# A change to a kernel

A Trainium2 kernel in Tile for eight cores. Each change is traced through the code before it is run; then its result is given, and at the end why.

## The inputs

From the reference program:

~~~python
kernel_name = 'mk_decoder_postln_d1_seqx_r8_ff77a2'
~~~

The reference program's inputs, by name, type and shape, before any split over the cores:

~~~text
x: bfloat16 [128, 64, 128]
ctx_1024: bfloat16 [128, 64, 128]
L0_attn_W_in: bfloat16 [384, 128]
L0_attn_W_out: bfloat16 [128, 128]
L0_attn_ln_g: bfloat16 [128]
L0_attn_ln_b: bfloat16 [128]
L0_xattn_ln1_g: bfloat16 [128]
L0_xattn_ln1_b: bfloat16 [128]
L0_xattn_ln2_g: bfloat16 [128]
L0_xattn_ln2_b: bfloat16 [128]
L0_xattn_Wq: bfloat16 [128, 1024]
L0_xattn_Wkv: bfloat16 [128, 2048]
L0_xattn_Wo: bfloat16 [1024, 128]
L0_ffn_W1: bfloat16 [8, 128, 512]
L0_ffn_b1: bfloat16 [8, 512]
L0_ffn_W2: bfloat16 [8, 512, 128]
L0_ffn_b2: bfloat16 [8, 128]
L0_ffn_Wg: bfloat16 [128, 8]
L0_ffn_bg: bfloat16 [8]
~~~

## The kernel

This version passes the check below.

~~~python
import numpy as np
import ml_dtypes
from concourse import bass, mybir
FP = mybir.dt.float32
BF = mybir.dt.bfloat16
AF = mybir.ActivationFunctionType
ALU = mybir.AluOpType
AX = mybir.AxisListType
LAG = 5
EARLY = 3
M1 = -1.0
NT = 8
EPS = 1e-5
SAFE = float(2.0 ** 64)
V_ON_DVE = (1, 3)
SPLIT = ((1, 6), (1, 7))
BLOCKS = [(0, 4), (4, 4)]
def input_shard_spec():
    ax = ("core_a", "core_b", "hbm")
    return {"x": (ax, None, None), "ctx_1024": (ax, None, None)}
def kernel(tc, ins, outs):
    with tc.nc.allow_low_precision(reason="bf16 matmul operands"):
        _body(tc, ins, outs)
def _tables():
    inv = 1.0 / 10000.0 ** (np.arange(0, 64, 2, dtype=np.float32) / 64)
    fr = np.arange(64, dtype=np.float32)[:, None] * inv[None, :]
    fr = np.repeat(fr, 2, axis=-1)
    sg = np.tile(np.array([-1.0, 1.0], np.float32), 32)
    cs = np.concatenate([np.cos(fr), np.sin(fr) * sg], axis=1)
    cs = np.concatenate([cs, cs], axis=0)
    blk = np.kron(np.eye(2), np.ones((64, 64)))
    eye = np.eye(128)
    return np.concatenate([eye, 2 * eye, blk, cs], axis=1).astype(ml_dtypes.bfloat16)
def _sel():
    s = np.zeros((16, 16, 128), np.float32)
    for j in range(16):
        s[j, j, :] = 1.0
    return s.reshape(16, 2048).astype(ml_dtypes.bfloat16)
def _body(tc, ins, outs):
    nc = tc.nc
    V, S, G, T = nc.vector, nc.scalar, nc.gpsimd, nc.tensor
    tab_d = nc.inline_tensor(_tables(), name="tab_const")
    sel_d = nc.inline_tensor(_sel(), name="sel_const")
    with (
        tc.sbuf_pool(name="const", bufs=1) as cp,
        tc.sbuf_pool(name="w2", bufs=2) as wp,
        tc.sbuf_pool(name="w3", bufs=3) as wp3,
        tc.sbuf_pool(name="w6", bufs=6) as wp6,
        tc.psum_pool(name="pb", bufs=4) as pb,
        tc.psum_pool(name="pm", bufs=4) as pm,
    ):
        whole = tc.block(schedule_with_timeline_sim=True)
        whole.__enter__()
        xv = ins["x"].rearrange("b s d -> (b s) d").rearrange("(t p) d -> p t d", p=128)
        cv = ins["ctx_1024"].rearrange("b s d -> (b s) d").rearrange("(t p) d -> p t d", p=128)
        X = cp.tile([128, NT, 128], BF, name="X")
        C = cp.tile([128, NT, 128], BF, name="C")
        tab = cp.tile([128, 512], BF, name="tab")
        win = cp.tile([128, 3, 128], BF, name="win")
        vecA = cp.tile([2, 128], BF, name="vecA")
        vecB = cp.tile([4, 128], BF, name="vecB")
        wq = cp.tile([128, 1024], BF, name="wq")
        wkv = cp.tile([128, 2048], BF, name="wkv")
        wout = cp.tile([128, 128], BF, name="wout")
        nc.sync.dma_start(out=X[:, 0:2, :], in_=xv[:, 0:2, :])
        nc.sync.dma_start(out=tab[:], in_=tab_d[:, :])
        nc.sync.dma_start(out=win[:], in_=ins["L0_attn_W_in"].rearrange("(c p) d -> p c d", p=128))
        for i, n in enumerate(["L0_attn_ln_g", "L0_attn_ln_b"]):
            nc.sync.dma_start(out=vecA[i:i + 1, :], in_=ins[n][:].unsqueeze(0))
        nc.sync.dma_start(out=C[:, 0:2, :], in_=cv[:, 0:2, :])
        nc.sync.dma_start(out=wq[:], in_=ins["L0_xattn_Wq"][:, :])
        nc.sync.dma_start(out=wkv[:, 0:1024], in_=ins["L0_xattn_Wkv"][:, 0:1024])
        nc.sync.dma_start(out=wout[:], in_=ins["L0_attn_W_out"][:, :])
        for i, n in enumerate(["L0_xattn_ln1_g", "L0_xattn_ln1_b", "L0_xattn_ln2_g", "L0_xattn_ln2_b"]):
            nc.sync.dma_start(out=vecB[i:i + 1, :], in_=ins[n][:].unsqueeze(0))
        nc.sync.dma_start(out=X[:, 2:4, :], in_=xv[:, 2:4, :])
        nc.sync.dma_start(out=C[:, 2:4, :], in_=cv[:, 2:4, :])
        nc.sync.dma_start(out=wkv[:, 1024:2048], in_=ins["L0_xattn_Wkv"][:, 1024:2048])
        nc.sync.dma_start(out=X[:, 4:8, :], in_=xv[:, 4:8, :])
        nc.sync.dma_start(out=C[:, 4:8, :], in_=cv[:, 4:8, :])
        wo = cp.tile([128, 8, 128], BF, name="wo")
        nc.sync.dma_start(out=wo[:], in_=ins["L0_xattn_Wo"].rearrange("(p c) d -> p c d", c=8))
        wg = cp.tile([128, 8], BF, name="wg")
        nc.sync.dma_start(out=wg[:], in_=ins["L0_ffn_Wg"][:, :])
        bg = cp.tile([128, 8], BF, name="bg")
        nc.sync.dma_start(out=bg[:], in_=ins["L0_ffn_bg"][:].unsqueeze(0).to_broadcast([128, 8]))
        b2 = cp.tile([128, 128], BF, name="b2")
        nc.gpsimd.memset(b2[:], 0.0)
        nc.sync.dma_start(out=b2[0:8, :], in_=ins["L0_ffn_b2"][:, :])
        gTs = {}
        for k in (0, 1, "r"):
            gTs[k] = cp.tile([128, 4, 128], BF, name=f"gT{k}")
            nc.gpsimd.memset(gTs[k][:], 0.0)
        b1r = cp.tile([8, 512], BF, name="b1r")
        nc.sync.dma_start(out=b1r[:], in_=ins["L0_ffn_b1"][:, :])
        w1 = cp.tile([128, 8, 512], BF, name="w1")
        nc.sync.dma_start(out=w1[:], in_=ins["L0_ffn_W1"].rearrange("e d f -> d e f"))
        w2 = cp.tile([128, 8, 4, 128], BF, name="w2")
        nc.sync.dma_start(out=w2[:], in_=ins["L0_ffn_W2"].rearrange("e (p c) d -> p e c d", c=4))
        sel = cp.tile([16, 16, 128], BF, name="sel")
        nc.sync.dma_start(out=sel[:].rearrange("p a b -> p (a b)"), in_=sel_d[:, :])
        idn, idn2, blk = tab[:, 0:128], tab[:, 128:256], tab[:, 256:384]
        cos, sin = tab[:, 384:448], tab[:, 448:512]
        nh = cp.tile([128, 16], FP, name="nh")
        V.memset(nh[:], -0.5)
        ones = cp.tile([128, 128], BF, name="ones")
        V.memset(ones[:], 1.0)
        NV = 8
        Vt = cp.tile([128, NV, 16, 66], BF, name="Vt")
        V.memset(Vt[:, :, :, 64:66], 1.0)
        X2T = cp.tile([128, NT * 128], BF, name="X2T")
        warm = cp.tile([128, 1], FP, name="warm")
        S.activation(warm[:], nh[:, 0:1], AF.Exp)
        def rstd(out, var, n, eps=EPS):
            ve = wp6.tile([128, 16], FP, name="ve")
            V.tensor_scalar(ve[:, 0:n], var, scalar1=eps, scalar2=None, op0=ALU.add)
            G.tensor_tensor(out, ve[:, 0:n], nh[:, 0:n], op=ALU.pow)
        col = cp.tile([128, 6], FP, name="col")
        winT = cp.tile([128, 384], BF, name="winT")
        woutT = cp.tile([128, 128], BF, name="woutT")
        KVT = cp.tile([128, 16, 128], BF, name="KVT")
        X1 = cp.tile([128, NT, 128], BF, name="X1")
        Mt = cp.tile([128, 16, 128], BF, name="Mt")
        def stats(src, n):
            mv = wp6.tile([128, 4, 2], FP, name="mv")
            for i in range(n):
                st = wp6.tile([128, 6], FP, name="st")
                V.bn_stats(st[:], src(i))
                V.bn_aggr(mv[:, i, :], st[:])
            return mv
        def lnapply(eng, out, src, mean, rs):
            eng.tensor_scalar(out, src, scalar1=mean, scalar2=rs, op0=ALU.subtract, op1=ALU.mult)
        def vec_cols(v, i0, n):
            pv = pm.tile([128, 8], BF, name="m")
            T.transpose(pv[:, 0:n], v[:], idn[0:n, 0:n])
            V.tensor_copy(col[:, i0:i0 + n], pv[:, 0:n])
        def win_prep():
            pw = pm.tile([128, 512], BF, name="m")
            for c in range(3):
                T.transpose(pw[:, c * 128:(c + 1) * 128], win[:, c, :], idn)
            V.tensor_copy(winT[:], pw[:, 0:384])
        def wout_prep():
            pw2 = pm.tile([128, 128], BF, name="m")
            T.transpose(pw2[:], wout[:], idn)
            S.copy(woutT[:], pw2[:])
        ops = []
        def us(x):
            return (x - 22.4) / 1.5
        def at(when, fn):
            ops.append((when, len(ops), fn))
        class Rec:
            pass
        def stage1(t0, n, early, plan):
            r = Rec()
            def s_x():
                r.mv = stats(lambda i: X[:, t0 + i, :], n)
                r.rs = wp.tile([128, 2], FP, name="rsx")
                rstd(r.rs[:, 0:n], r.mv[:, 0:n, 1], n)
            def s_c():
                r.mc = stats(lambda i: C[:, t0 + i, :], n)
                r.rc = wp.tile([128, 2], FP, name="rsc")
                rstd(r.rc[:, 0:n], r.mc[:, 0:n, 1], n)
            def s_zx():
                r.z = wp.tile([128, n, 128], BF, name=f"zx{n}")
                for i in range(n):
                    lnapply(V if early else G, r.z[:, i, :], X[:, t0 + i, :], r.mv[:, i, 0:1], r.rs[:, i:i + 1])
            def s_zc():
                r.zc = wp.tile([128, n, 128], BF, name=f"zc{n}")
                for i in range(n):
                    lnapply(V if early else G, r.zc[:, i, :], C[:, t0 + i, :], r.mc[:, i, 0:1], r.rc[:, i:i + 1])
            def s_xt():
                p = pm.tile([128, n, 128], BF, name="m")
                for i in range(n):
                    T.transpose(p[:, i, :], r.z[:, i, :], idn)
                r.xnT = wp.tile([128, n, 128], BF, name=f"xnT{n}")
                S.activation(r.xnT[:], p[:], AF.Identity, scale=col[:, 0:1], bias=col[:, 1:2])
                r.qkv = wp.tile([128, n, 384], BF, name=f"qkv{n}")
                r.ss = wp.tile([128, 2, n], FP, name=f"ss{n}")
                r.rn = wp.tile([128, 2, n], FP, name=f"rn{n}")
            def s_ct():
                pc = pm.tile([128, n, 128], BF, name="m")
                for i in range(n):
                    T.transpose(pc[:, i, :], r.zc[:, i, :], idn)
                S.activation(KVT[:, 2 * t0:2 * t0 + 2 * n, 0:64], pc[:].rearrange("p t (b k) -> p (t b) k", b=2), AF.Identity, scale=col[:, 2:3], bias=col[:, 3:4])
            def s_qkv(i):
                pq = pb.tile([128, 512], FP, name="b")
                T.matmul(pq[:, 0:384], lhsT=r.xnT[:, i, :], rhs=winT[:], start=True, stop=True)
                S.copy(r.qkv[:, i, :], pq[:, 0:384])
            def s_ss(i):
                for j in range(2):
                    sq = wp.tile([128, 128], BF, name="sq")
                    hv = r.qkv[:, i, j * 128:(j + 1) * 128]
                    V.tensor_tensor_reduce(out=sq[:], in0=hv, in1=hv, op0=ALU.mult, op1=ALU.add, scale=1.0, scalar=1e-6, accum_out=r.ss[:, j, i:i + 1])
            def s_rn():
                G.tensor_tensor(r.rn[:].rearrange("p j i -> p (j i)"), r.ss[:].rearrange("p j i -> p (j i)"), nh[:, 0:2 * n], op=ALU.pow)
            def s_rot():
                qk4 = r.qkv[:, :, 0:256].rearrange("p t (q r) -> p t q r", q=2)[:, :, :, 0:64]
                t2 = wp.tile([128, n, 2, 64], BF, name=f"t2{n}")
                E = V
                sn2 = sin.rearrange("p (i two) -> p i two", two=2)
                src = qk4.rearrange("p t q (i two) -> p t q i two", two=2)
                dst = t2[:].rearrange("p t q (i two) -> p t q i two", two=2)
                for o in range(2):
                    E.tensor_tensor(dst[:, :, :, :, o], src[:, :, :, :, 1 - o], sn2[:, :, o].unsqueeze(1).unsqueeze(1).to_broadcast([128, n, 2, 32]), op=ALU.mult)
                E.tensor_tensor(qk4, qk4, cos.unsqueeze(1).unsqueeze(1).to_broadcast([128, n, 2, 64]), op=ALU.mult)
                E.tensor_tensor(qk4, qk4, t2[:], op=ALU.add)
            def s_kv():
                r.kvp = wp.tile([128, n, 128], BF, name=f"kvp{n}")
                for i in range(n):
                    V.scalar_tensor_tensor(r.kvp[:, i, :], in0=r.qkv[:, i, 128:256], scalar=r.rn[:, 1, i:i + 1], in1=r.qkv[:, i, 256:384], op0=ALU.mult, op1=ALU.mult)
            def s_pa():
                r.pa = pm.tile([128, n, 128], FP, name="m")
                T.matmul(r.pa[:].rearrange("p a b -> p (a b)"), lhsT=blk, rhs=r.kvp[:].rearrange("p a b -> p (a b)"), start=True, stop=True)
                r.y = wp.tile([128, n, 128], BF, name=f"y{n}")
                for i in range(n):
                    V.scalar_tensor_tensor(r.y[:, i, :], in0=r.qkv[:, i, 0:128], scalar=r.rn[:, 0, i:i + 1], in1=r.pa[:, i, :], op0=ALU.mult, op1=ALU.mult)
            def s_yt():
                py = pm.tile([128, n, 128], BF, name="m")
                for i in range(n):
                    T.transpose(py[:, i, :], r.y[:, i, :], idn)
                r.yT = wp.tile([128, n, 128], BF, name=f"yT{n}")
                S.copy(r.yT[:], py[:])
            def s_u():
                r.pu = pm.tile([128, n, 128], FP, name="m")
                for i in range(n):
                    T.matmul(r.pu[:, i, :], lhsT=r.yT[:, i, :], rhs=woutT[:], start=True, stop=False)
                    T.matmul(r.pu[:, i, :], lhsT=idn2, rhs=X[:, t0 + i, :], start=False, stop=True)
                r.mu = stats(lambda i: r.pu[:, i, :], n)
                ve2 = wp.tile([128, 2, n], FP, name=f"ve2{n}")
                V.tensor_scalar(ve2[:, 0, :], r.mu[:, 0:n, 1], scalar1=EPS, scalar2=None, op0=ALU.add)
                V.tensor_scalar(ve2[:, 1, :], r.mu[:, 0:n, 1], scalar1=1.0 + EPS, scalar2=EPS * EPS, op0=ALU.mult, op1=ALU.add)
                r.rs2 = wp.tile([128, 2, n], FP, name=f"rs2{n}")
                r.cc = wp.tile([128, n], FP, name=f"cc{n}")
                r.ve2 = ve2
                G.tensor_tensor(r.rs2[:, 1, :], ve2[:, 1, :], nh[:, 0:n], op=ALU.pow)
            def s_zl():
                r.zl = wp.tile([128, n, 128], BF, name=f"zl{n}")
                for i in range(n):
                    lnapply(V, r.zl[:, i, :], r.pu[:, i, :], r.mu[:, i, 0:1], r.rs2[:, 1, i:i + 1])
            def s_lt():
                pl = pm.tile([128, n, 128], BF, name="m")
                for i in range(n):
                    T.transpose(pl[:, i, :], r.zl[:, i, :], idn)
                S.activation(KVT[:, 2 * t0:2 * t0 + 2 * n, 64:128], pl[:].rearrange("p t (b k) -> p (t b) k", b=2), AF.Identity, scale=col[:, 4:5], bias=col[:, 5:6])
            def s_x1():
                G.tensor_tensor(r.rs2[:, 0, :], r.ve2[:, 0, :], nh[:, 0:n], op=ALU.pow)
                G.tensor_tensor(r.cc[:], r.rs2[:, 0, :], r.rs2[:, 1, :], op=ALU.mult)
                G.tensor_tensor(r.cc[:], r.cc[:], r.ve2[:, 1, :], op=ALU.mult)
                for i in range(n):
                    G.tensor_scalar(X1[:, t0 + i, :], r.zl[:, i, :], scalar1=r.cc[:, i:i + 1], scalar2=None, op0=ALU.mult)
            fns = dict(x=s_x, c=s_c, zx=s_zx, zc=s_zc, xt=s_xt, ct=s_ct, q0=lambda: s_qkv(0), q1=lambda: s_qkv(1), s0=lambda: s_ss(0), s1=lambda: s_ss(1),
                       rn=s_rn, rot=s_rot, kv=s_kv, pa=s_pa, yt=s_yt, u=s_u, zl=s_zl, lt=s_lt, x1=s_x1)
            for (when, k) in plan:
                at(when, fns[k])
        qT = cp.tile([128, 8, 128], BF, name="qT")
        kT = cp.tile([128, 8, 128], BF, name="kT")
        def wm_t(src, dst, half):
            p = pm.tile([128, 4, 128], BF, name="m")
            for c in range(4):
                cc = 4 * half + c
                T.transpose(p[:, c, :], src[:, cc * 128:(cc + 1) * 128], idn)
            S.copy(dst[:, 4 * half:4 * half + 4, :], p[:])
        def wm_m(half):
            mv = Mt[:].rearrange("p (c two) d -> p c two d", two=2)
            pe = pb.tile([128, 4, 128], FP, name="b")
            pd = pb.tile([128, 4, 128], FP, name="b")
            for k in range(4):
                c = 4 * half + k
                T.matmul(pe[:, k, :], lhsT=qT[0:64, c, :], rhs=kT[0:64, c, :], start=True, stop=True)
                T.matmul(pd[:, k, :], lhsT=qT[64:128, c, :], rhs=kT[64:128, c, :], start=True, stop=True)
            S.copy(mv[:, 4 * half:4 * half + 4, 0, :], pe[:])
            S.copy(mv[:, 4 * half:4 * half + 4, 1, :], pd[:])
        X2 = cp.tile([128, NT, 128], BF, name="X2")
        gates = cp.tile([128, NT, 8], FP, name="gates")
        acc = cp.tile([128, NT, 128], FP, name="acc")
        tiles = {}
        rall = cp.tile([128, NT, 16], FP, name="rall")
        def a_init(t):
            st = Rec()
            st.QK = wp3.tile([128, 2, 16, 64], BF, name="QK")
            tiles[t] = st
            st.vs = t
            st.kv = KVT[:, 2 * t:2 * t + 2, :]
            st.x1, st.x2, st.x2T = X1[:, t, :], X2[:, t, :], X2T[:, t * 128:(t + 1) * 128]
        redo = Rec()
        redo.on = False
        def big(shape, dt):
            return pm.tile(shape, dt, name="m") if redo.on else pb.tile(shape, dt, name="b")
        def a_qk(t, i):
            st = tiles[t]
            lT = st.kv[:, :, 64:128]
            p = big([128, 4, 128], FP)
            for h in range(4):
                T.matmul(p[:, h, :], lhsT=Mt[:, i * 4 + h, :], rhs=lT, start=True, stop=True)
            S.copy(st.QK[:, :, i * 4:i * 4 + 4, :].rearrange("p b h q -> p h b q"), p[:].rearrange("p h (b q) -> p h b q", b=2))
        def a_v(t, i):
            b, n = i // 2, i % 2
            vs = (2 * tiles[t].vs + b) % NV
            p = big([128, 512], FP)
            T.matmul(p[:], lhsT=tiles[t].kv[:, b, :], rhs=wkv[:, 1024 + n * 512:1024 + (n + 1) * 512], start=True, stop=True)
            dst = Vt[:, vs, 8 * n:8 * n + 8, 0:64]
            src = p[:].rearrange("p (h d) -> p h d", h=8)
            if i in V_ON_DVE:
                V.tensor_copy(dst, src)
            else:
                S.copy(dst, src)
        def a_max(t, i):
            st = tiles[t]
            if i == 0:
                st.mx = wp3.tile([128, 16], FP, name="mx")
            p = big([128, 4, 128], FP)
            for b in range(2):
                for k in range(2):
                    T.matmul(p[:, b * 2 + k, :], lhsT=st.QK[:, b, 4 * i + 2 * k:4 * i + 2 * k + 2, :], rhs=st.kv[:, b, :], start=True, stop=True)
            V.reduce_max(st.mx[:, 4 * i:4 * i + 4], p[:], axis=AX.X)
        def a_maxT(t):
            st = tiles[t]
            nm = wp.tile([128, 16], BF, name="nm")
            V.tensor_scalar(nm[:], st.mx[:], scalar1=-1.0, scalar2=None, op0=ALU.mult)
            p = pm.tile([16, 128], BF, name="m")
            T.transpose(p[:], nm[:], idn)
            st.mT = wp3.tile([16, 128], BF, name="mT")
            V.tensor_copy(st.mT[:], p[:])
        def b_s(t, i, tm=False):
            st = tiles[t]
            if i == 0:
                st.PT = wp.tile([128, 4, 2, 4, 64], BF, name="PT")
                st.On = wp.tile([128, 16, 64], BF, name="On")
            p = big([128, 2, 4, 64], FP)
            for b in range(2):
                T.matmul(p[:, b], lhsT=st.kv[:, b, :], rhs=st.QK[:, b, 4 * i:4 * i + 4, :], start=True, stop=not tm)
                if tm:
                    for k in range(2):
                        T.matmul(p[:, b, 2 * k:2 * k + 2, :], lhsT=sel[:, i * 4 + b * 2 + k, :], rhs=st.mT[:], start=False, stop=(k == 1))
            S.activation(st.PT[:, i].rearrange("p b h q -> p (b h q)"), p[:].rearrange("p b h q -> p (b h q)"), AF.Exp, scale=0.125)
        def b_o(t, i0, tm=False):
            st = tiles[t]
            ps = {}
            for i in (i0, i0 + 1):
                ps[i] = pm.tile([128, 4, 66], FP, name="m")
                for h in range(4):
                    for b in range(2):
                        T.matmul(ps[i][64 * b:64 * b + 64, h, 0:65], lhsT=st.PT[:, i, b, h, :], rhs=Vt[:, (2 * st.vs + b) % NV, 4 * i + h, 0:65], start=True, stop=True)
            for i in (i0, i0 + 1):
                r = wp.tile([128, 4], FP, name="r")[:] if tm else rall[:, t, 4 * i:4 * i + 4]
                V.reciprocal(r, ps[i][:, :, 64])
                V.tensor_tensor(st.On[:, 4 * i:4 * i + 4, :], ps[i][:, :, 0:64], r.unsqueeze(2).to_broadcast([128, 4, 64]), op=ALU.mult)
        def c_piece(t, i):
            st = tiles[t]
            if i == 0:
                pt = pm.tile([128, 8, 128], BF, name="m")
                Of = st.On[:].rearrange("p h d -> p (h d)").rearrange("p (j c) -> p c j", c=8)
                for c in range(8):
                    T.transpose(pt[:, c, :], Of[:, c, :], idn)
                st.OT = wp.tile([128, 8, 128], BF, name="OT")
                V.tensor_copy(st.OT[:], pt[:])
            elif i == 1:
                st.pu = pm.tile([128, 128], FP, name="m")
                for c in range(8):
                    T.matmul(st.pu[:], lhsT=st.OT[:, c, :], rhs=wo[:, c, :], start=(c == 0), stop=False)
                T.matmul(st.pu[:], lhsT=idn, rhs=st.x1, start=False, stop=True)
                st.mv = stats(lambda _: st.pu[:], 1)
                st.rs = wp.tile([128, 1], FP, name="rso")
                rstd(st.rs[:], st.mv[:, 0, 1:2], 1)
            elif i == 2:
                lnapply(V, st.x2, st.pu[:], st.mv[:, 0, 0:1], st.rs[:])
            else:
                p2 = pm.tile([128, 128], BF, name="m")
                T.transpose(p2[:], st.x2, idn)
                V.tensor_copy(st.x2T, p2[:])
        views = {}
        for bi, (t0, nb) in enumerate(BLOCKS):
            views[bi] = (X2T[:, t0 * 128:(t0 + nb) * 128], gates[:, t0:t0 + nb, :], acc[:, t0:t0 + nb, :])
        def toks(bi, w):
            return views[bi][0].rearrange("p (j w) -> p w j", w=4)[:, w, :]
        rts = {}
        def r_logits(bi):
            nb = 4
            rt = rts[bi] = Rec()
            pg = pm.tile([128, 4, 8], FP, name="m")
            for w in range(nb):
                T.matmul(pg[:, w, :], lhsT=toks(bi, w), rhs=wg[:], start=True, stop=True)
            lg = rt.lg = wp.tile([128, 4, 8], FP, name="lg")
            V.tensor_tensor(lg[:, 0:nb, :], pg[:, 0:nb, :], bg[:].unsqueeze(1).to_broadcast([128, nb, 8]), op=ALU.add)
            m8 = rt.m8 = wp.tile([128, 4, 8], FP, name="m8")
            for w in range(nb):
                V.max(out=m8[:, w, :], in_=lg[:, w, :])
            df = wp.tile([128, 4], FP, name="df")
            V.tensor_tensor(df[:, 0:nb], m8[:, 0:nb, 0], m8[:, 0:nb, 1], op=ALU.subtract)
            th = rt.th = wp.tile([128, 4], FP, name="th")
            S.activation(th[:, 0:nb], df[:, 0:nb], AF.Tanh, scale=0.5)
        def r_gates(bi):
            nb = 4
            rt = rts[bi]
            lg, m8, th = rt.lg, rt.m8, rt.th
            g2 = wp.tile([128, 4], FP, name="g2")
            V.tensor_scalar(g2[:, 0:nb], th[:, 0:nb], scalar1=-0.5, scalar2=0.5, op0=ALU.mult, op1=ALU.add)
            eq = wp.tile([128, 4, 8], FP, name="eq")
            ge = wp.tile([128, 4, 8], FP, name="ge")
            def bc(ap):
                return ap.unsqueeze(2).to_broadcast([128, nb, 8])
            V.tensor_tensor(eq[:, 0:nb], lg[:, 0:nb], bc(m8[:, 0:nb, 0]), op=ALU.is_equal)
            V.tensor_tensor(ge[:, 0:nb], lg[:, 0:nb], bc(m8[:, 0:nb, 1]), op=ALU.is_ge)
            V.tensor_tensor(eq[:, 0:nb], eq[:, 0:nb], bc(th[:, 0:nb]), op=ALU.mult)
            V.tensor_tensor(eq[:, 0:nb], eq[:, 0:nb], bc(g2[:, 0:nb]), op=ALU.add)
            V.tensor_tensor(views[bi][1], eq[:, 0:nb], ge[:, 0:nb], op=ALU.mult)
            gb = rt.gb = wp.tile([128, 4, 8], BF, name="gb")
            V.tensor_copy(gb[:, 0:nb], views[bi][1])
        def r_gt(bi):
            nb = 4
            rt = rts[bi]
            gb = rt.gb
            pgt = pm.tile([8, 4, 128], BF, name="m")
            for w in range(nb):
                T.transpose(pgt[:, w, :], gb[:, w, :], idn)
            rt.gT = gTs[bi]
            V.tensor_copy(rt.gT[0:8], pgt[:])
        def r_acc(bi):
            nb = 4
            gT = rts[bi].gT
            pz = pm.tile([128, 4, 128], FP, name="m")
            for w in range(nb):
                T.matmul(pz[:, w, :], lhsT=gT[:, w, :], rhs=b2[:], start=True, stop=False)
                T.matmul(pz[:, w, :], lhsT=toks(bi, w), rhs=idn, start=False, stop=True)
            V.tensor_copy(views[bi][2], pz[:, 0:nb])
        hs = {}
        early = {}
        def f_early(c, again=False):
            p = early[1, 0, c] if again else pb.tile([128, 512], FP, name="b")
            early[1, 0, c] = p
            T.matmul(p[:], lhsT=w1[:, 0, :].rearrange("p (j c) -> p c j", c=4)[:, c, :], rhs=X2T[:, 512:1024], start=True, stop=True)
        def f_h(bi, e, c):
            t0, nb = BLOCKS[bi]
            n = nb * 128
            if c == 0 and (bi, e) not in hs:
                hs[bi, e] = wp3.tile([128, 4, 512], BF, name="hT")
            w1e = w1[:, e, :].rearrange("p (j c) -> p c j", c=4)
            p = early.get((bi, e, c))
            if p is None:
                p = pb.tile([128, 512], FP, name="b")
                T.matmul(p[:, 0:n], lhsT=w1e[:, c, :], rhs=X2T[:, t0 * 128:t0 * 128 + n], start=True, stop=True)
            S.activation(hs[bi, e][:, c, 0:n], p[:, 0:n], AF.Gelu, bias=b1c[:, c, e:e + 1])
        def f_half(e, c, half):
            t0, nb = BLOCKS[1]
            if (c, half) == (0, 0):
                hs[1, e] = wp3.tile([128, 4, 512], BF, name="hT")
            p = pb.tile([128, 512], FP, name="b")
            xs = X2T[:, t0 * 128:(t0 + nb) * 128].rearrange("p (j w) -> p j w", w=4)[:, :, 2 * half:2 * half + 2]
            T.matmul(p[:, 0:256], lhsT=w1[:, e, :].rearrange("p (j c) -> p c j", c=4)[:, c, :], rhs=xs, start=True, stop=True)
            S.activation(hs[1, e][:, c, 256 * half:256 * half + 256], p[:, 0:256], AF.Gelu, bias=b1c[:, c, e:e + 1])
        def f_y(bi, e, w):
            t0, nb = BLOCKS[bi]
            n = nb * 128
            py = pm.tile([128, 1, 128], FP, name="m")
            hv = hs[bi, e][:, :, 0:n].rearrange("p c (j w) -> p c w j", w=nb)
            if (bi, e) in SPLIT:
                hv = hs[bi, e][:].rearrange("p c (a j w) -> p c a w j", a=2, w=2)[:, :, w // 2]
            for c in range(4):
                T.matmul(py[:, 0, :], lhsT=hv[:, c, w % 2 if (bi, e) in SPLIT else w, :], rhs=w2[:, e, c, :], start=(c == 0), stop=(c == 3))
            t = t0 + w
            V.scalar_tensor_tensor(acc[:, t, :], in0=py[:, 0, :], scalar=gates[:, t, e:e + 1], in1=acc[:, t, :], op0=ALU.mult, op1=ALU.add)
        of = outs[0].rearrange("(r b) s d -> r (b s) d", r=8)
        fin = {}
        def f_stat(t):
            fin[t] = stats(lambda i: acc[:, t, :], 1)
        def f_norm(bi, w0, n):
            t0, nb = BLOCKS[bi]
            rs = wp3.tile([128, 4], FP, name="rsf")
            ve = wp6.tile([128, 16], FP, name="ve")
            for i in range(n):
                V.tensor_scalar(ve[:, i:i + 1], fin[t0 + w0 + i][:, 0, 1:2], scalar1=EPS, scalar2=None, op0=ALU.add)
            G.tensor_tensor(rs[:, 0:n], ve[:, 0:n], nh[:, 0:n], op=ALU.pow)
            X3 = cp.tile([128, n, 128], BF, name=f"X3_{bi}_{w0}")
            for i in range(n):
                t = t0 + w0 + i
                lnapply(V, X3[:, i, :], acc[:, t, :], fin[t][:, 0, 0:1], rs[:, i:i + 1])
            every = cp.tile([128, 8, n, 128], BF, name=f"every{bi}_{w0}")
            with tc.collective(replica_groups=[list(range(8))], shared_outs=[every[:]], sems=1) as cc:
                (recv,) = cc.sems
                inc = cc.remote_dma_broadcast_einops(every[:], X3[:], remote_sem=recv, repeat="R p t f -> S p R t f")
                cc.wait_inc(recv, inc, acquire=[every[:]])
            dst = of[:, t0 * 128:(t0 + nb) * 128, :].rearrange("r (p w) d -> p r w d", w=nb)[:, :, w0:w0 + n, :].rearrange("p r w d -> p r (w d)")
            nc.sync.dma_start(out=dst, in_=every[:].rearrange("p r w d -> p r (w d)"))
        epsc = cp.tile([128, 1], FP, name="epsc")
        V.memset(epsc[:], EPS)
        tl = Rec()
        tl.mv, tl.rs, tl.x3, tl.ev = {}, {}, {}, {}
        def t_table():
            tl.warm = cp.tile([128, 1], FP, name="warm2")
            S.activation(tl.warm[:], hs[1, 7][:, 3, 0:1], AF.Sqrt, scale=0.0, bias=epsc[:])
        def t_stat(w0):
            t0 = BLOCKS[1][0]
            tl.mv[w0] = stats(lambda i: acc[:, t0 + w0 + i, :], 2)
        def t_rs(w0):
            mv = tl.mv[w0]
            tl.rs[w0] = rs = wp.tile([128, 4], FP, name="rst")
            if w0 == 0:
                rstd(rs[:, 0:2], mv[:, 0:2, 1], 2)
                return
            sd = wp.tile([128, 2], FP, name="sd")
            S.activation(sd[:], mv[:, 0:2, 1], AF.Sqrt, bias=epsc[:])
            V.reciprocal(rs[:, 0:2], sd[:])
        def t_apply(w0):
            t0 = BLOCKS[1][0]
            mv, rs = tl.mv[w0], tl.rs[w0]
            tl.x3[w0] = X3 = cp.tile([128, 2, 128], BF, name=f"X3_t{w0}")
            lnapply(V, X3[:, 0, :], acc[:, t0 + w0, :], mv[:, 0, 0:1], rs[:, 0:1])
            lnapply(V, X3[:, 1, :], acc[:, t0 + w0 + 1, :], mv[:, 1, 0:1], rs[:, 1:2])
        def t_send():
            t0, nb = BLOCKS[1]
            ev = [cp.tile([128, 8, 2, 128], BF, name=f"every_t{w0}") for w0 in (0, 2)]
            with tc.collective(replica_groups=[list(range(8))], shared_outs=[e[:] for e in ev], sems=2) as cc:
                incs = [cc.remote_dma_broadcast_einops(ev[k][:], tl.x3[2 * k][:], remote_sem=cc.sems[k], repeat="R p t f -> S p R t f") for k in range(2)]
                for k in range(2):
                    cc.wait_inc(cc.sems[k], incs[k], acquire=[ev[k][:]])
            for k in range(2):
                dst = of[:, t0 * 128:(t0 + nb) * 128, :].rearrange("r (p w) d -> p r w d", w=nb)[:, :, 2 * k:2 * k + 2, :].rearrange("p r w d -> p r (w d)")
                nc.sync.dma_start(out=dst, in_=ev[k][:].rearrange("p r w d -> p r (w d)"))
        b1c = cp.tile([128, 4, 8], FP, name="b1c")
        def bias1():
            p = pm.tile([128, 4, 8], BF, name="m")
            b1v = b1r[:].rearrange("e (p c) -> e c p", c=4)
            for c in range(4):
                T.transpose(p[:, c, :], b1v[:, c, :], idn[0:8, 0:8])
            V.tensor_copy(b1c[:], p[:])
        flag = Rec()
        def f_flag():
            ra = rall[:].rearrange("p t h -> p (t h)")
            ex = wp.tile([128, 2], FP, name="ex")
            V.reduce_max(ex[:, 0:1], ra, axis=AX.X)
            V.tensor_reduce(ex[:, 1:2], ra, axis=AX.X, op=ALU.min)
            bad = wp.tile([128, 2], BF, name="bad")
            V.tensor_scalar(bad[:, 0:1], ex[:, 0:1], scalar1=SAFE, scalar2=None, op0=ALU.is_gt)
            V.tensor_scalar(bad[:, 1:2], ex[:, 1:2], scalar1=1.0 / SAFE, scalar2=None, op0=ALU.is_lt)
            pf = pm.tile([1, 2], FP, name="m")
            T.matmul(pf[:], lhsT=ones[:, 0:1], rhs=bad[:], start=True, stop=True)
            fl = cp.tile([1, 2], FP, name="fl")
            V.tensor_copy(fl[:], pf[:])
            flag.t = cp.tile([1, 1], mybir.dt.int32, name="fli")
            V.tensor_tensor(flag.t[:], fl[:, 0:1], fl[:, 1:2], op=ALU.add)
        def f_flag_load():
            flag.v = nc.values_load(flag.t[:], min_val=0, max_val=256)
        def f_redo(pending):
            with tc.If(flag.v != 0):
                redo.on = True
                with tc.For_i(0, NT) as j:
                    a_init(0)
                    st = tiles[0]
                    kvl = wp.tile([128, 2, 128], BF, name="kvl")
                    xl = wp.tile([128, 3, 128], BF, name="xl")
                    V.tensor_copy(kvl[:], KVT[:, bass.ds(j * 2, 2), :])
                    V.tensor_copy(xl[:, 0:1, :], X1[:, bass.ds(j, 1), :])
                    st.kv = kvl[:]
                    st.x1, st.x2, st.x2T = xl[:, 0, :], xl[:, 1, :], xl[:, 2, :]
                    for i in range(4):
                        a_qk(0, i)
                        a_v(0, i)
                        a_max(0, i)
                    a_maxT(0)
                    for i in range(4):
                        b_s(0, i, True)
                    b_o(0, 0, True)
                    b_o(0, 2, True)
                    for i in range(4):
                        c_piece(0, i)
                    V.tensor_copy(X2[:, bass.ds(j, 1), :], xl[:, 1:2, :])
                    V.tensor_copy(X2T[:, bass.ds(j * 128, 128)], xl[:, 2, :])
                with tc.For_i(0, 2) as j:
                    xt = wp.tile([128, 512], BF, name="xt")
                    gl = wp.tile([128, 4, 8], FP, name="gl")
                    al = wp.tile([128, 4, 128], FP, name="al")
                    V.tensor_copy(xt[:], X2T[:, bass.ds(j * 512, 512)])
                    views["r"] = (xt[:], gl[:], al[:])
                    for fn in (r_logits, r_gates, r_gt, r_acc):
                        fn("r")
                    V.tensor_copy(gates[:, bass.ds(j * 4, 4), :], gl[:])
                    V.tensor_copy(acc[:, bass.ds(j * 4, 4), :], al[:])
                gm = wp.tile([128, 4, 8], FP, name="gm")
                V.tensor_copy(gm[:], gates[:, 0:4, :])
                for (e, w) in pending:
                    V.memset(gm[:, w, e:e + 1], 0.0)
                h6, h7 = hs[0, 6], hs[0, 7]
                with tc.For_i(0, 8) as j:
                    w1l = wp.tile([128, 512], BF, name="w1l")
                    w2l = wp.tile([128, 4, 128], BF, name="w2l")
                    bl = wp.tile([128, 4, 1], FP, name="bl")
                    gl = wp.tile([128, 4, 1], FP, name="gl1")
                    V.tensor_copy(h6[:], h7[:])
                    V.tensor_copy(w1l[:].unsqueeze(1), w1[:, bass.ds(j, 1), :])
                    V.tensor_copy(w2l[:].unsqueeze(1), w2[:, bass.ds(j, 1), :, :])
                    V.tensor_copy(bl[:], b1c[:, :, bass.ds(j, 1)])
                    V.tensor_copy(gl[:], gm[:, :, bass.ds(j, 1)])
                    for c in range(4):
                        p = big([128, 512], FP)
                        T.matmul(p[:], lhsT=w1l[:].rearrange("p (j c) -> p c j", c=4)[:, c, :], rhs=X2T[:, 0:512], start=True, stop=True)
                        S.activation(h7[:, c, :], p[:], AF.Gelu, bias=bl[:, c, :])
                    hv = h7[:].rearrange("p c (j w) -> p c w j", w=4)
                    for w in range(4):
                        py = pm.tile([128, 1, 128], FP, name="m")
                        for c in range(4):
                            T.matmul(py[:, 0, :], lhsT=hv[:, c, w, :], rhs=w2l[:, c, :], start=(c == 0), stop=(c == 3))
                        V.scalar_tensor_tensor(acc[:, w, :], in0=py[:, 0, :], scalar=gl[:, w, :], in1=acc[:, w, :], op0=ALU.mult, op1=ALU.add)
                for c in range(EARLY):
                    f_early(c, True)
                S.activation(warm[:], nh[:, 0:1], AF.Gelu)
        ET = mybir.EngineType
        LB = 1
        at(us(11.8), win_prep)
        at(us(12.0), lambda: vec_cols(vecA, 0, 2))
        at(us(14.8), lambda: wm_t(wq, qT, 0))
        at(us(15.0), lambda: wm_t(wq, qT, 1))
        at(us(15.6), lambda: wm_t(wkv, kT, 0))
        at(us(15.9), wout_prep)
        at(us(16.0), lambda: vec_cols(vecB, 2, 4))
        at(us(16.1), lambda: wm_t(wkv, kT, 1))
        at(us(17.4), lambda: wm_m(0))
        at(us(18.2), lambda: wm_m(1))
        chain = [(11.0, "x"), (12.2, "zx"), (12.5, "xt"), (13.3, "q0"), (13.4, "c"), (14.1, "s0"), (14.5, "rn"), (14.6, "rot"), (15.3, "kv"), (15.7, "pa"),
                 (15.8, "zc"), (16.3, "yt"), (16.5, "ct"), (16.9, "u"), (18.5, "zl"), (18.9, "lt"), (26.0, "x1")]
        stage1(0, 1, True, [(us(w), k) for (w, k) in chain])
        stage1(1, 1, True, [(us(w + (0.4 if k == "x" else 0.9)), k) for (w, k) in chain])
        pair = [(0, "x"), (1.5, "zx"), (1.9, "c"), (4, "xt"), (4.2, "zc"), (5, "q0"), (6, "q1"), (6.9, "s0"), (7.4, "s1"), (7.45, "rn"), (8.2, "rot"),
                (7.3, "ct"), (9.2, "kv"), (10, "pa"), (11.1, "yt"), (12.2, "u"), (13.7, "zl"), (14.4, "lt"), (17.5, "x1")]
        stage1(2, 2, True, [(-5 + 0.65 * w, k) for (w, k) in pair])
        stage1(4, 2, False, [(-0.8 + w, k) for (w, k) in pair])
        stage1(6, 2, False, [(7.2 + w, k) for (w, k) in pair])
        for t in range(NT):
            off = dict(zip((0, 1), (-1.2, -0.6))).get(t, 0)
            at(4 * t + off - 0.01, lambda t=t: a_init(t))
            for i in range(4):
                n = 4 * t + i + off
                at(n + 0.2, lambda t=t, i=i: a_qk(t, i))
                at(n + 0.6, lambda t=t, i=i: a_v(t, i))
                m = n + 4 * LB
                at(m + 0.4, lambda t=t, i=i: b_s(t, i))
                if i % 2:
                    at(m + 2.1, lambda t=t, i=i: b_o(t, i - 1))
            m = 4 * (t + LB)
            at(m + 6.7, lambda t=t: c_piece(t, 0))
            at(m + 8.7, lambda t=t: c_piece(t, 1))
            at(m + 10.7, lambda t=t: c_piece(t, 2))
            at(m + 11.7, lambda t=t: c_piece(t, 3))
        at(20.8, bias1)
        n = 4 * (NT + LB) - 0.05
        TFLAG, TIF = n + 6, n + 32 * 0.13 * 4 - 0.002
        ffn = {}
        def at2(when, fn, tag):
            ffn[fn] = tag
            at(when, fn)
        for bi, m in ((0, 4 * (4 + LB) + 9.4), (1, n + 10.4)):
            for d, fn in ((0, r_logits), (1, r_gates), (2.2, r_gt), (3.2, r_acc)):
                at(m + d * 0.8, lambda fn=fn, bi=bi: fn(bi))
        for bi, (t0, nb) in enumerate(BLOCKS):
            dt = 0.13 * nb
            for e in range(8):
                for c in range(4):
                    if (bi, e) in SPLIT:
                        ns = n - (4 * (e - 6) + c) * dt
                        for half in range(2):
                            k = ns + (4 * half + 2 * (e - 6) + 0.5 * c) * dt
                            at(k, lambda e=e, c=c, half=half: f_half(e, c, half))
                            if c // 2 == half:
                                at(ns + (4 * half + 2 * (e - 6) + 2 + 0.5 * (c % 2) + 1) * dt + 0.01, lambda bi=bi, e=e, c=c: f_y(bi, e, c))
                    else:
                        at(n, lambda bi=bi, e=e, c=c: f_h(bi, e, c))
                    if c < nb and (bi, e) not in SPLIT:
                        at2(n + (LAG + (3 if (bi, e) == (0, 6) else 0)) * dt + 0.01, lambda bi=bi, e=e, c=c: f_y(bi, e, c), (e, c) if bi == 0 else None)
                    n += dt
            m = n + (LAG - 4) * dt
            if bi == 0:
                for w0 in range(0, nb, 2):
                    at(m + (w0 + 1) * dt + 0.015, lambda bi=bi, w0=w0: (f_stat(BLOCKS[bi][0] + w0), f_stat(BLOCKS[bi][0] + w0 + 1)))
                    at(m + (w0 + 1) * dt + 0.016, lambda bi=bi, w0=w0: f_norm(bi, w0, 2))
        at(n + 0.001, t_table)
        m = n - 4 * dt + 5 * dt
        for k, (d, fn) in enumerate(((-2, lambda: t_stat(0)), (-2, lambda: t_rs(0)), (-1.5, lambda: t_apply(0)), (2, lambda: t_stat(2)), (2, lambda: t_rs(2)), (2, lambda: t_apply(2)), (2, t_send))):
            at(m + d * dt + 0.001 * k + 0.03, fn)
        for c in range(EARLY):
            at(TIF - 0.05 + 0.01 * c, lambda c=c: f_early(c))
        at(TFLAG, f_flag)
        at(TIF - 0.2, f_flag_load)
        ops.sort(key=lambda o: (o[0], o[1]))
        pending = [ffn[fn] for (when, _, fn) in ops if when > TIF and ffn.get(fn)]
        assert all(e >= 6 for (e, w) in pending)
        at(TIF, lambda: f_redo(pending))
        ops.sort(key=lambda o: (o[0], o[1]))
        for (when, _, fn) in ops:
            if when < TIF:
                fn()
        whole.__exit__(None, None, None)
        for (when, _, fn) in ops:
            if when >= TIF:
                fn()
~~~

## The check

Each version is built for the chip and then run in the instruction-level simulator with its race detector on. The run must end, and the outputs must be finite and agree with the reference within bounds. A version can fail by a data race, a semaphore race, a deadlock, NaN or inf, wrong values, a read of memory that it has not written, or a refusal by the build. The simulator fills memory that was never written with NaN and refuses most reads of bytes that still belong to an earlier tile. Tile gives a tile its slot at its first write; tiles of one tag take their slots in the order in which the code first writes them, while other ready work may be reordered; a deadlock over slots is found when the kernel is built. The race detector takes semaphore waits and drains, with what follows from them, as order. Queue order serves between TensorE's matmuls and transposes, except in the row-tile case below; on another engine it does not order a compute instruction's write after an earlier compute instruction's read, whatever the distance. It also counts as data races, when nothing orders them, two engines on one PSUM bank and 32-partition quadrant, reads included; two matmuls from different row tiles of one tiling mode into one bank and quadrant; and two Pool instructions in which different Q7 cores both read or both write the same 16 partitions, the cores being counted from each operand's start partition. A wait on an engine's compute instruction covers its earlier compute instructions. Most reads of SBUF or PSUM bytes last written under another tensor's name are refused, padding included.

## Change 1, to the kernel above

~~~diff
--- before.py
+++ after.py
@@ -634,8 +634,8 @@
                 m = n + 4 * LB
                 at(m + 0.4, lambda t=t, i=i: b_s(t, i))
                 if i % 2:
-                    at(m + 2.1, lambda t=t, i=i: b_o(t, i - 1))
-            m = 4 * (t + LB)
+                    at(m + 2.1 - (1.5 if t == NT - 1 else 0), lambda t=t, i=i: b_o(t, i - 1))
+            m = 4 * (t + LB) - {NT - 2: 0, NT - 1: 1}.get(t, 0)
             at(m + 6.7, lambda t=t: c_piece(t, 0))
             at(m + 8.7, lambda t=t: c_piece(t, 1))
             at(m + 10.7, lambda t=t: c_piece(t, 2))
~~~

### Trace

1. Hunk by hunk.
   - `at(m + 2.1 - (1.5 if t == NT - 1 else 0), ...)`: the two `b_o` calls of t = 7 move 1.5 units earlier. They touch PSUM tag "m", `PT`, `Vt`, `On` and `rall`.
   - `m = 4 * (t + LB) - {NT - 2: 0, NT - 1: 1}.get(t, 0)`: t = 6 is unchanged and the four `c_piece` calls of t = 7 move 1 unit earlier. They touch tag "m", `OT`, `On`, `mv`, `st`, `ve`, `rso`, `X2` and `X2T`. No shape, operand, semaphore or pool size changes.

2. New times, first hunk. For t = 7, `off` is 0, so n = 28 + i and the inner m = 32 + i.
   - `b_s(7,i)` runs at 32.4, 33.4, 34.4 and 35.4.
   - `b_o(7,0)` is at 33 + 0.6 = 33.6 (it was 35.1). `b_o(7,2)` is at 35.6 (it was 37.1).

   Does `b_o` come before the scores it reads? It reads `st.PT[:, i, b, h, :]` for i0 and i0+1. The pair (0,1) is written by 33.4 and the pair (2,3) by 35.4, so each call follows its second `b_s` by 0.2. `ops.sort` keeps that order, and the Exp-to-matmul dependency is one Tile tracks. An i = 0 call was never scheduled, because of `if i % 2`.

3. Is `Vt` filled, and not yet overwritten? `a_v(7,i)` runs at 28.6 to 31.6 and writes slots (14+b)%8 = 6 and 7, all before 33.6. The previous owner of those slots, t = 3, is last read by `b_o(3,2)` at 12+3+4+2.1 = 21.1. No later t reuses them before the redo. Column 64 holds the ones of `V.memset(Vt[:, :, :, 64:66], 1.0)`. Closed by these times.

4. `On`, two slots: is a third one live when `On(7)` is first written at 33.6?
   - `On(5)` is last read by `c_piece(5,0)` at 24 + 6.7 = 30.7.
   - `On(6)` is written at 31.1 and 33.1, then read at 28 + 6.7 = 34.7.

   At 33.6 only `On(6)` is live, so the slot of `On(5)` is available and its release depends on nothing later in code. First-write order stays 5, 6, 7, since 31.1 precedes 33.6. `PT(7)` is still first written at 32.4, after `PT(5)`'s last read at 29.1; `PT(6)` ends at 33.1.

5. Second hunk for t = 7: m = 31, so the pieces run at 37.7, 39.7, 41.7 and 42.7. For t = 6 they stay at 34.7, 36.7, 38.7 and 39.7.

   Does `c_piece(7,0)` read a complete `On`? The last writer is `b_o(7,2)` at 35.6, before 37.7. The `st.x1` of t = 7 comes from `stage1(6, 2, ...)` "x1" at 7.2 + 17.5 = 24.7, before 39.7.

6. Can tag "m" (four banks) jam?
   - The long holder is `st.pu`, from piece 1 to piece 2: t = 6 holds 36.7 to 38.7 and t = 7 holds 39.7 to 41.7. They do not overlap.
   - Inside the first window sits `c_piece(7,0)` with one tile, plus the `f_y` tiles from about 38.56, each written and read inside one call.
   - Inside the second, `c_piece(6,3)` at 39.7 ties with `c_piece(7,1)`; either order needs two tiles.
   - `b_o(7,2)` at 35.6 needs two banks while no `pu` is held; it formerly fell inside t = 6's window.
   - `f_flag` at 41.95 now follows the release at 41.7.

   At most three banks are held at once by code order, so no waiting tile depends on a later release.

7. Small pools: `OT(7)` at 37.7 needs the slot of `OT(5)`, read at 32.7. `rso` has two slots and its holds for t = 6 and t = 7 are disjoint. `mv` has six; stage 1 is over, and `f_stat` is scheduled only past 52.

8. Consumers: `f_flag` at 35.95 + 6 = 41.95 reads all of `rall`; its last write is now at 35.6. `r_logits(1)` at 46.35 reads `X2T` written by 42.7. TIF is 52.588, so every moved call stays in the first part and the redo sees the same state.

9. PSUM hazards: does the earlier `b_o` share a bank with other work? Each `ps[i]` is its own tile. Its two writers go to partitions 0–63 and 64–127, different column tiles with full K = 128. The Trainium skill's PSUM page says different column tiles may access one bank at once on disjoint partitions. DVE reads only follow through Tile's dependencies.

10. Weighing: the change is a reordering in which every producer still precedes its consumer. The riskiest new access is the write of `On(7)` at 33.6 while `On(6)` awaits its read at 34.7; it is closed by `wp` having `bufs=2` and `On(5)` ending at 30.7. The remaining doubt is a slot interaction in the timeline scheduler. The forecast is that the version passes.

Verdict before the run: it passes the check (chance of passing: 94 in 100).

### Result

The version passed the check.

## Why change 1 passed

A near version read memory that it had not written, or went out of bounds:

~~~text
concourse.bass_interp.WorkerFailure: Worker process crashed during simulation: 1 (exit code 1), 2 (exit code 1), 3 (exit code 1), 4 (exit code 1), 5 (exit code 1), 6 (exit code 1), 7 (exit code 1), 8 (exit code 1)
Worker 1 raised RuntimeError: Attempt to read data for sbuf tensor PT_1641 (id: 246) accessed memory that's potentially conflicting with
- PT_1336 (line 327, id: 223)
(The other workers' errors are in this exception's `raised`, and on stderr.)
~~~

From that version to this one:

~~~diff
--- before.py
+++ after.py
@@ -635,6 +635,6 @@
                 at(m + 0.4, lambda t=t, i=i: b_s(t, i))
                 if i % 2:
-                    at(m + 2.1 - (2 if t == NT - 1 else 0), lambda t=t, i=i: b_o(t, i - 1))
-            m = 4 * (t + LB) - {NT - 2: 0, NT - 1: 3}.get(t, 0)
+                    at(m + 2.1 - (1.5 if t == NT - 1 else 0), lambda t=t, i=i: b_o(t, i - 1))
+            m = 4 * (t + LB) - {NT - 2: 0, NT - 1: 1}.get(t, 0)
             at(m + 6.7, lambda t=t: c_piece(t, 0))
             at(m + 8.7, lambda t=t: c_piece(t, 1))
~~~

The tightest place is the `PT` read of t = 7. `b_o(t, i0)` reads `st.PT[:, i, b, h, :]` for i0 and i0+1, and only `b_s` writes those parts. For odd i, `b_s` stands at m + 0.4 and `b_o` now at m + 2.1 - 1.5 = m + 0.6. The writes at 33.4 and 35.4 therefore precede the calls at 33.6 and 35.6 in code order, and `ops.sort` keeps that. Tile can then record each read as depending on its write. The margin is 0.2.

The near version subtracted 2, giving m + 0.1: `b_o(7,0)` at 33.1 and `b_o(7,2)` at 35.1, each before its second `b_s`. `PT(7)` already had its slot from `b_s(7,0)` at 32.4, but part 1 was unwritten at 33.1. `PT` sits in `wp` with `bufs=2`, so those bytes last belonged to `PT(5)`. That matches the message's read of `PT_1641` against `PT_1336`; that the two are t = 7 and t = 5 is likely, as the message does not say.

The deciding rule, from the code, is that a reader must come after its writer in code order, because Tile takes dependencies from that order. The near version's `c_piece` shift of 3 is not what the message names. The pass settles only the simulator run; a chip run is not run.

The trace in hindsight. Step 2 decided it: it set each `b_o` call 0.2 after its second `b_s`, the inequality that the near version broke.

Step 10 is false: "The riskiest new access is the write of `On(7)` at 33.6". The riskiest is the `PT` read at 33.6, after the write at 33.4; the `On` read that frees the slot needed was at 30.7, 2.9 earlier. The other recounted numbers agree with the code. Step 6 left out that `b_o(7,0)` at 33.6 falls in the `pu` hold of t = 5, 32.7 to 34.7; two banks plus one is three, so its bound stands.

The result settles the doubt about slots in the scheduler for this build.

To carry over. When a scheduled call is moved earlier by a constant, compute its new time against the last write of every part of the tile it reads, because a partly written tile in a reused slot still holds an earlier tile's bytes.
